# A change to a kernel

A Trainium2 kernel in Tile. Each change is traced through the code before it is run; then its result is given, and at the end why.

## The inputs

From the reference program:

~~~python
kernel_name = 'mk_cond_resid_d1_seqx_r2_c37050'
_drawn_inputs = setup_inputs
def setup_inputs(seed: int=0):
    np.random.seed(seed)
    _w = jnp.asarray
    def _rec_inputs():
        import jax
        import jax.numpy as jnp
        _rk = jax.random.key(seed)
        x = 7.22e-05 + 1 * jax.random.normal(jax.random.fold_in(_rk, 1), (8, 512, 1024), jnp.float32)
        _lenS = 512 - jax.random.randint(jax.random.fold_in(_rk, 7), (8,), 0, max(1, 512 // 4) + 1, jnp.int32)
        _lenS2 = 512 - jax.random.randint(jax.random.fold_in(_rk, 8), (8,), 0, max(1, 512 // 4) + 1, jnp.int32)
        cond_2048 = jax.random.bernoulli(jax.random.fold_in(_rk, 11), 0.5063, (8, 1024)).astype(jnp.float32)
        return (x, cond_2048)
    x, cond_2048 = _rec_inputs()
    def _L0_cond_setup():
        import jax, jax.numpy as jnp
        import numpy as np
        NH = 8
        NEG = -1e+30
        key = jax.random.key(seed)
        k1, k2, k3, k4 = jax.random.split(key, 4)
        B, D, T = (4, 512, 1024)
        x = jax.random.normal(k1, (B, D, T), dtype=jnp.float32)
        mask = jax.random.randint(k2, (B, T), 0, 2).astype(jnp.float32)
        lim = float(np.sqrt(6.0 / (D + D)))
        Wq = jax.random.uniform(k3, (D, D), dtype=jnp.float32, minval=-lim, maxval=lim)
        Wo = jax.random.uniform(k4, (D, D), dtype=jnp.float32, minval=-lim, maxval=lim)
        return {'x': x, 'mask': mask, 'Wq': Wq, 'Wo': Wo}
    _L0_cond_all = _L0_cond_setup()
    _L0_cond_in = {k: v for k, v in _L0_cond_all.items() if k in ('Wq', 'Wo')}
    del _L0_cond_all
    return {'x': x, 'cond_2048': cond_2048, 'L0_cond_Wq': _L0_cond_in['Wq'], 'L0_cond_Wo': _L0_cond_in['Wo']}
def setup_inputs(seed=0):
    import zlib
    import numpy as np
    out = dict(_drawn_inputs(seed))
    spreads = {}
    factors = {}
    for name, (base, spread) in spreads.items():
        noise = np.random.default_rng([zlib.crc32(name.encode()), seed]).standard_normal(out[name].shape)
        drawn = base * np.exp(spread * noise) if base else spread * noise
        out[name] = jnp.asarray(drawn.astype(out[name].dtype))
    for name, factor in factors.items():
        out[name] = (out[name] * factor).astype(out[name].dtype)
    return out
~~~

## The kernel

This version passes the check below. Parts that the changes do not touch are left out, as marked.

~~~python
import math
from collections import deque
from contextlib import ExitStack
import concourse.bass as bass
import concourse.tile as tile
from concourse import mybir
from concourse.masks import make_identity
from concourse._compat import with_exitstack
F32 = mybir.dt.float32
I32 = mybir.dt.int32
AF = mybir.ActivationFunctionType
ALU = mybir.AluOpType
AX = mybir.AxisListType
# ... lines 14 to 18 left out
Q = 32
ENGINES = [getattr(mybir.EngineType, e) for e in ("PE", "Activation", "DVE", "Pool", "SP")]
SHORT = 544
LONG = 576
TINY = 1e-26
@with_exitstack
def attention_of_all_tokens(ctx, tc, x, mask, out, ident, wqT, woT):
    nc = tc.nc
    B, D, T = x.shape
    P = 128
    DK = D // NH
    SCALE = 1.0 / math.sqrt(DK)
    ND = D // P
    NT = T // P
    NB = 512
    NN = T // NB
    G = NB // P
    A = P // Q
    sb = ctx.enter_context(tc.tile_pool(name="gsb", bufs=2))
    ps = ctx.enter_context(tc.tile_pool(name="gps", bufs=2, space=PSUM))
    dr = ctx.enter_context(tc.tile_pool(name="gdr", bufs=2, space=DRAM))
    def bank(name):
        return ps.tile([P, NB], F32, tag="t", name=name, bufs=4)
# ... lines 42 to 64 left out
    def prep_tasks(b, pr):
        nm = f"{b}_{pr}"
        qT = sb.tile([P, T], F32, tag="qT", name=f"qT_{nm}", bufs=1)
        def project(n):
            cols = slice(n * NB, (n + 1) * NB)
            pq = bank(f"pq_{nm}_{n}")
            for dc in range(ND):
                nc.tensor.matmul(
                    pq,
                    wqT[:, dc, pr * P : (pr + 1) * P],
                    xs[b][dc][:, cols],
                    start=(dc == 0),
                    stop=(dc == ND - 1),
                )
            nc.scalar.copy(qT[:, cols], pq)
            if n < NN - 1:
                return
            for h in range(2):
                rows = slice(h * DK, (h + 1) * DK)
                q2 = sb.tile([P, T], F32, tag="q2", name=f"q2_{nm}_{h}", bufs=3)
                nc.sync.dma_start(q2[0:DK, :], qT[rows, :])
                nc.sync.dma_start(q2[DK:P, 0:NB], qT[rows, NB:T])
                nc.sync.dma_start(q2[DK:P, NB:T], qT[rows, 0:NB])
                k2 = sb.tile([P, NB], F32, tag="k2", name=f"k2_{nm}_{h}", bufs=3)
                nc.gpsimd.tensor_tensor(k2, q2[:, 0:NB], ncs[b], ALU.mult)
                q2s[b, pr, h], k2s[b, pr, h] = q2, k2
        def values():
            v = sb.tile([P, T], F32, tag="v", name=f"v_{nm}", bufs=1)
            nc.vector.transpose(
                v.rearrange("p (j b) -> p b j", j=Q), qT.rearrange("p (b j) -> p b j", j=Q)
            )
            vds[b, pr] = dr.tile([P, T], F32, tag="vd", name=f"vd_{nm}", bufs=3)
            nc.sync.dma_start(vds[b, pr], v)
        return [lambda n=n: project(n) for n in range(NN)] + [values]
    vds = {}
    def spread(b, pr, h):
        if (b, pr) not in vds:
# ... lines 102 to 110 left out
    def scores(u):
        b, pr, h, c = u
        nm = "%d_%d_%d_%d" % u
        q2, k2 = q2s[b, pr, h], k2s[b, pr, h]
        s = ps.tile([P, T], F32, tag="s", name=f"s_{nm}")
        for r in range(2):
            at = (c * P + r * NB) % T
            nc.tensor.matmul(
                s[:, r * NB : (r + 1) * NB],
                q2[r * DK : (r + 1) * DK, at : at + P],
# ... lines 121 to 136 left out
    def turn(u):
        b, pr, h, c = u
        nc.vector.transpose(
            rs[b, pr, h][:, :, c, :], es.pop(u).rearrange("p (b j) -> p b j", j=Q)
        )
    def invert(head):
        ris[head] = sb.tile([P, NT], F32, tag="ri", name="ri_%d_%d_%d" % head)
        nc.vector.reciprocal(ris[head], sums.pop(head))
    def shares(head):
        b, pr, h = head
        nm = "%d_%d_%d" % head
        ri = ris.pop(head)
        pt = bank(f"pr_{nm}")
        nc.tensor.transpose(pt[:NT, :P], ri, ident)
        rt = sb.tile([NT, P], F32, tag="rt", name=f"rt_{nm}")
        nc.scalar.copy(rt, pt[:NT, :P])
# ... lines 153 to 160 left out
    def attend(head, part):
        b, pr, h = head
        nm = "%d_%d_%d" % head
        v4, r = v4s[head], rs[head]
        if part == 0:
            avs[head] = [bank(f"av_{nm}_{a}") for a in range(A)]
# ... lines 167 to 190 left out
        for a in range(A):
            for m in range(2):
                nc.scalar.copy(
# ... lines 194 to 206 left out
        if h == 1 and pr == ND - 1:
            outs.extend(lambda ec=ec, n=n: output(b, ec, n) for n in range(NN) for ec in range(ND))
    def output(b, ec, n):
        nm = f"{b}_{ec}_{n}"
        cols = slice(n * NB, (n + 1) * NB)
        xr = sb.tile([P, NB], F32, tag="xr", name=f"xr_{nm}")
        nc.sync.dma_start(xr, x[b, ec * P : (ec + 1) * P, cols])
        po = bank(f"po_{nm}")
        for dc in range(ND):
            nc.tensor.matmul(
                po,
                woT[:, dc, ec * P : (ec + 1) * P],
# ... lines 219 to 223 left out
        nc.scalar.copy(o, po)
# ... lines 225 to 229 left out
    with tc.manual_schedule():
# ... lines 231 to 237 left out
        for i in range(len(heads) + 1):
            head = heads[i] if i < len(heads) else None
            before = heads[i - 1] if i else None
            if head:
# ... lines 242 to 246 left out
                elif pr == ND - 2 and b + 1 < B:
                    load_batch(b + 1)
                    load_mask(b + 1)
            for s in range(NT // 2):
# ... lines 251 to 258 left out
                if s in (1, 2) and before:
                    attend(before, s - 1)
                    if s == 2 and order.index(before[:2]) + 1 < len(order):
                        spread(*order[order.index(before[:2]) + 1], before[2])
# ... lines 263 to 267 left out
                if s == 0 and before:
                    shares(before)
        while outs:
            outs.popleft()()
def attention_of_kept_tokens(ctx, tc, x, mask, wq, wo, out, ident, wqT, woT, verdict, flag):
    nc = tc.nc
    B, D, T = x.shape
    P = 128
    DK = D // NH
    SCALE = 1.0 / math.sqrt(DK)
    ND = D // P
    NT = T // P
    NB = 512
    NN = T // NB
    G = NB // P
    A = P // Q
    NQ = 4
    NC = -(-LONG // P)
    LAST = NC - 1
    LP = LAST * P
    W = NC * P
    assert LP < SHORT < LONG == LP + DK and DK == P // 2
    NK = KH = END = 0
    sizes, places = [], []
    def fit_to(n):
        nonlocal NK, KH, END
        NK, KH, END = n, n // 2, n - LP
        assert DK % END == 0
        sizes[:] = [P] * LAST + [END]
        places[:] = [slice(END + c * P, END + (c + 1) * P) for c in range(LAST)] + [slice(0, END)]
    sb = ctx.enter_context(tc.tile_pool(name="fsb", bufs=2))
    ps = ctx.enter_context(tc.tile_pool(name="fps", bufs=2, space=PSUM))
    dr = ctx.enter_context(tc.tile_pool(name="fdr", bufs=2, space=DRAM))
    keep = ctx.enter_context(tc.tile_pool(name="keep", bufs=1))
# ... lines 302 to 305 left out
    key = keep.tile([P, NC], F32, name="key")
# ... lines 307 to 310 left out
    pads = keep.tile([P, B, NC], F32, name="pads")
    pens = keep.tile([P, B, NC], F32, name="pens")
    low = keep.tile([P, 2, LAST], F32, name="low")
    lowest = keep.tile([P, DK], F32, name="lowest")
    sums = [keep.tile([P, 2, LAST], F32, name=f"sums_{i}") for i in range(2)]
# ... lines 316 to 320 left out
    half = keep.tile([P, NC], F32, name="half")
    middle = keep.tile([P, NC], F32, name="middle")
# ... lines 323 to 325 left out
    def bank(name, tag="t"):
        if shared["all"]:
            shared["n"] += 1
            tag = "ta"[shared["n"] % 2]
        return ps.tile([P, NB], F32, tag=tag, name=name, bufs=2)
# ... lines 331 to 346 left out
    def queries_of(b):
        parts[b] = sb.tile([P, KH], F32, tag="part", name=f"part_{b}")
        for r in range(2):
            rows = slice(r * DK, (r + 1) * DK)
            nc.gpsimd.tensor_scalar(
                parts[b][rows, :],
                count[rows, r * KH : (r + 1) * KH],
# ... lines 354 to 357 left out
    def turn_first(i):
        n = T // NQ
        r, at = divmod(i * n, NB)
        xt = sb.tile([P, 2, 2, KH], F32, tag="e", name=f"xt_0_{i}", bufs=6)
        xt = xt.rearrange("p a b k -> p (a b k)")[:, : n // Q * P].rearrange("p (k c) -> p k c", c=P)
        nc.vector.transpose(
            xt.rearrange("p k (d f) -> p k d f", d=ND),
            xs[0][r][:, :, at : at + n].rearrange("p d (k t) -> p k d t", t=Q),
        )
        for a in range(A):
            to = xds[0][i * n : (i + 1) * n, a * P : (a + 1) * P]
            queue = nc.gpsimd if a % 2 else nc.sync
            queue.dma_start(to.rearrange("(k t) c -> t k c", t=Q), xt[a * Q : (a + 1) * Q, :, :])
    def mean_first():
        xbars[0] = keep.tile([P, ND, NN], F32, name="xbar_0")
        for r in range(NN):
            nc.vector.tensor_reduce(xbars[0][:, :, r], xs[0][r], axis=AX.X, op=ALU.add)
    def warm(n, block):
        pt = bank("warm")
        for i in range(n):
            nc.tensor.transpose(pt[:, :P], block, ident)
    def search_first(rank):
        pr = ps.tile([P, 2, NB], F32, tag="s", name="ranks_0")
        for chunk in range(NT):
            r, at = divmod(chunk * P, NB)
            nc.tensor.matmul(
                pr[:, r, at : at + P],
                ident[: B * NT, chunk : chunk + 1].to_broadcast([B * NT, P]),
# ... lines 386 to 389 left out
        found = sb.tile([P, NC], F32, tag="found", name="found_0")
        source = keep.tile([P, NC], I32, name="source_0")
        searches[0] = None, found, source
        pr = pr.rearrange("p r t -> p (r t)")
        for i in range(NC):
# ... lines 395 to 404 left out
        _, found, source = searches[0]
        nc.vector.scalar_tensor_tensor(source, found, 0.5, middle, ALU.mult, ALU.add)
    def turn(b, i):
        n = T // NQ
        r, at = divmod(i * n, NB)
# ... lines 410 to 413 left out
        nc.vector.transpose(
            xt.rearrange("p k (d f) -> p k d f", d=ND),
            xs[b][r][:, :, at : at + n].rearrange("p d (k t) -> p k d t", t=Q),
        )
        def store():
            for a in range(A):
                to = xds[b][i * n : (i + 1) * n, a * P : (a + 1) * P]
                nc.sync.dma_start(
                    to.rearrange("(k t) c -> t k c", t=Q), xt[a * Q : (a + 1) * Q, :, :]
                )
        stores[1].append(store)
    def add_features(b, i):
        r, d = divmod(i, ND)
        if i == 0:
            xbars[b] = sb.tile([P, ND, NN], F32, tag="xbar", name=f"xbar_{b}")
        junk = sb.tile([P, NB], F32, tag="junka", name=f"junka_{b}_{i}", bufs=1)
        nc.scalar.activation(junk, xs[b][r][:, d, :], AF.Copy, accum_out=xbars[b][:, d, r : r + 1])
    def mean_of(b):
        total = sb.tile([P, ND], F32, tag="total", name=f"total_{b}")
        nc.vector.tensor_tensor(total, xbars[b][:, :, 0], xbars[b][:, :, 1], ALU.add)
        xmeans[b] = sb.tile([P, ND, A], F32, tag="mean", name=f"mean_{b}")
        nc.vector.tensor_tensor(
            xmeans[b],
            total.unsqueeze(2).to_broadcast([P, ND, A]),
            quadrant.unsqueeze(1).to_broadcast([P, ND, A]),
            ALU.mult,
        )
    def place_ranks(b):
        rank = sb.tile([P, T], F32, tag="rank", name=f"rank_{b}", bufs=1)
        found = sb.tile([P, NC], F32, tag="found", name=f"found_{b}")
        source = sb.tile([P, NC], I32, tag="source", name=f"source_{b}")
# ... lines 445 to 455 left out
        n = T - i * P
        nc.vector.tensor_scalar(
            junk[:, :n], rank[:, i * P :], key[:, col], 0.0, ALU.is_le, ALU.add, accum_out=found[:, col]
        )
        nc.vector.tensor_scalar(
            source[:, col], found[:, col], float(i * P), float(T), ALU.add, ALU.min
        )
    def gather(b, i):
        n = sizes[i]
        if i == 0:
            xins[b] = []
        xin = sb.tile([P, D], F32, tag="xin", name=f"xin_{b}_{i}", bufs=NC)
        nc.gpsimd.indirect_dma_start(
            out=xin[:n, :],
            out_offset=None,
            in_=xds[b],
# ... lines 472 to 481 stand in the diff
            )
        m = min(n, NK - 1 - i * P)
        (copy or nc.scalar.copy)(
# ... lines 485 to 507 stand in the diff
                wqT[:, d, pr * P : (pr + 1) * P],
                xcs[b][:, d, cols],
# ... lines 510 to 515 stand in the diff
            nc.scalar.copy(
# ... lines 517 to 537 stand in the diff
        nc.scalar.activation(sq, vs[pair], AF.Square)
        lengths = sb.tile([P, 2 * NC], F32, tag="len", name=f"len_{nm}")
        nc.vector.tensor_reduce(
            lengths,
            sq.rearrange("p c (h d) -> p (c h) d", h=2),
            axis=AX.X,
            op=ALU.add,
# ... lines 545 to 556 stand in the diff
    es, rbs, cTs, shares = {}, {}, {}, {}
    def scores(pair, c):
        qT, nm = qTs[pair], "%d_%d_%d" % (*pair, c)
        heads = [slice(h * DK, (h + 1) * DK) for h in range(2)]
        keys = slice(c * P, c * P + (P if c < LAST else DK))
        queries = [slice(hf * KH, (hf + 1) * KH) for hf in range(2)]
        bias = biases[pair][:, c : c + 1]
        if c < LAST:
            e = sb.tile([P, 2, 2, KH], F32, tag="e", name=f"e_{nm}", bufs=6)
            ss = [ps.tile([P, 2, NB], F32, tag="s", name=f"s_{nm}_{h}") for h in range(2)]
            for hf in range(2):
                for h in range(2):
                    for r in range(2):
                        nc.tensor.matmul(
                            ss[h][r * DK : (r + 1) * DK, hf, :KH],
                            qT[heads[h], c * P + r * DK : c * P + (r + 1) * DK],
                            qT[heads[h], queries[hf]],
# ... lines 574 to 576 left out
            for h in range(2):
                nc.scalar.activation(
                    e[:, :, h, :],
                    ss[h][:, :, :KH],
# ... lines 581 to 585 left out
        else:
            e = sb.tile([P, 1, 2, KH], F32, tag="el", name=f"el_{nm}")
            s = ps.tile([P, 2, NB], F32, tag="s", name=f"s_{nm}")
            for hf in range(2):
                to = slice(hf * DK, (hf + 1) * DK)
                for h in range(2):
                    nc.tensor.matmul(
                        s[to, h, :KH], qT[heads[h], keys], qT[heads[h], queries[hf]], start=True, stop=True
                    )
            nc.scalar.activation(e[:, 0, :, :], s[:, :, :KH], AF.Exp, bias=bias, scale=SCALE)
            share = sb.tile([P, LAST], F32, tag="share", name=f"share_{nm}")
            nc.scalar.activation(share, biases[pair][:, :LAST], AF.Exp)
            shares[pair] = share
        es[pair, c] = e
    def add_ends(pair):
        b, pr = pair
        e = es[pair, LAST]
        for h in range(2):
            junk = sb.tile([P, T], F32, tag="junk", name=f"junk_{b}_{pr}_{h}", bufs=1)
            nc.vector.tensor_tensor_reduce(
                junk[:, :KH], e[:, 0, h, :], parts[b], 1.0, 0.0, ALU.mult, ALU.add, ends[pr % 2][:, h : h + 1]
            )
    def weigh(pair, av, c, hf, first, last):
        v, e = vs[pair], es[pair, c]
        for h in range(2):
            head = slice(h * DK, (h + 1) * DK)
            keys = slice(0, P) if c < LAST else slice(hf * DK, (hf + 1) * DK)
            nc.tensor.matmul(
                av[head, :KH],
                v[keys, c, head],
                e[keys, hf if c < LAST else 0, h, :],
# ... lines 617 to 620 left out
    def weigh_quarters(pair, c, crossed):
        v, e = vs[pair], es[pair, c]
        for r in range(2):
            keys = slice(r * DK, (r + 1) * DK)
            hf = 1 - r if crossed else r
            for h in range(2):
                head = slice(h * DK, (h + 1) * DK)
                nc.tensor.matmul(
                    avs[pair][hf][head, :KH],
                    v[keys, c, head],
                    e[keys, hf, h, :],
                    start=(c == 0 and not crossed),
                    stop=(c == LAST - 1 and crossed),
                )
    def begin_attend(pair):
        nm = "%d_%d" % pair
        avs[pair] = [bank(f"av_{nm}_{hf}", "a") for hf in range(2)]
        for c in range(LAST // 2):
            weigh_quarters(pair, c, False)
    def go_on_attend(pair):
        for hf in range(2):
            weigh(pair, avs[pair][hf], LAST, hf, 0, LAST - 1)
        for c in range(LAST // 2, LAST):
            weigh_quarters(pair, c, False)
    def end_attend(pair):
        for c in range(LAST):
            weigh_quarters(pair, c, True)
        cTs[pair] = sb.tile([P, NK], F32, tag="cT", name="cT_%d_%d" % pair, bufs=ND + 3)
        for hf in range(2):
            nc.scalar.copy(cTs[pair][:, hf * KH : (hf + 1) * KH], avs[pair][hf][:, :KH])
    def attend(pair):
        nm = "%d_%d" % pair
        cTs[pair] = sb.tile([P, NK], F32, tag="cT", name=f"cT_{nm}", bufs=ND + 3)
        for hf in range(2):
            av = bank(f"av_{nm}_{hf}", "a")
            for c in range(NC):
                weigh(pair, av, c, hf, 0, LAST)
            nc.scalar.copy(cTs[pair][:, hf * KH : (hf + 1) * KH], av[:, :KH])
    def attend_last(pair):
        nm = "%d_%d" % pair
        inv = inverses(pair)
        cTs[pair] = sb.tile([P, NK], F32, tag="cT", name=f"cT_{nm}", bufs=ND + 3)
        for hf in range(2):
            cols = slice(hf * KH, (hf + 1) * KH)
            av = bank(f"av_{nm}_{hf}")
            for c in range(NC):
                weigh(pair, av, c, hf, 0, LAST)
                if hf == 0 and c == 1:
                    spread(pair, inv)
                    sum_last(pair)
            nc.vector.tensor_tensor(cTs[pair][:, cols], av[:, :KH], rbs[pair][:, cols], ALU.mult)
        nc.vector.tensor_copy(cTs[pair][:, NK - 1 : NK], qTs.pop(pair)[:, W - 1 : W])
    def spread(pair, inv):
        rb = rbs[pair] = sb.tile([P, W], F32, tag="rb", name="rb_%d_%d" % pair)
        for at, n in ((0, LAST), (LAST, 1)):
            pt = bank("rb_%d_%d" % (pair[1], at))
            for i in range(n):
                for h in range(2):
                    nc.tensor.matmul(
                        pt[h * DK : (h + 1) * DK, i * P : (i + 1) * P],
                        inv[:, h, at + i : at + i + 1].to_broadcast([P, DK]),
                        ident,
# ... lines 683 to 685 left out
            nc.scalar.copy(rb[:, at * P : (at + n) * P], pt[:, : n * P])
    def inverses(pair):
        b, pr = pair
        acc, ri = sums[pr % 2], ris[pr % 2]
        full = shares.pop(pair)
        nc.vector.scalar_tensor_tensor(
            full, full, lacks[:, b : b + 1], pads[:, b, :LAST], ALU.mult, ALU.add
        )
        nc.vector.tensor_tensor(acc, acc, full.unsqueeze(1).to_broadcast([P, 2, LAST]), ALU.add)
        nc.vector.tensor_tensor(low, low, acc, ALU.min)
        nc.vector.tensor_scalar(acc, acc, TINY, None, ALU.max)
        inv = ri[:, : 2 * NC].rearrange("p (h c) -> p h c", h=2)
        nc.vector.reciprocal(inv[:, :, :LAST], acc)
        nc.vector.tensor_scalar(inv[:, :, LAST], ends[pr % 2], pads[:, b, LAST:NC], None, ALU.add)
        return inv
    def invert(pair):
        b, pr = pair
# ... lines 703 to 706 left out
        row = dr.tile([2, NC, A, Q], F32, tag="row", name=f"row_{b}_{pr}")
        for a in range(A):
            nc.sync.dma_start(
                row[:, :, a, :].rearrange("h c j -> (h c) j"), rt[a * Q : a * Q + 2 * NC, :]
# ... lines 711 to 718 left out
    def sum_last(pair):
        rb = rbs[pair]
        end = rb[:, LP : LP + DK]
        nc.vector.tensor_tensor(end, end, rb[:, LP + DK : W], ALU.add)
        nc.vector.tensor_tensor(lowest, lowest, end, ALU.min)
        nc.vector.tensor_scalar(end, end, TINY, None, ALU.max)
        nc.vector.reciprocal(end, end)
    def contexts(pair):
        sum_last(pair)
        cT, rb = cTs[pair], rbs.pop(pair)
        nc.vector.tensor_tensor(cT, cT, rb[:, :NK], ALU.mult)
        nc.vector.tensor_copy(cT[:, NK - 1 : NK], qTs.pop(pair)[:, W - 1 : W])
    ods, gs, xrs = {}, {}, {}
    copies, rests = [], deque()
    def output(b, i, wait=False):
# ... lines 734 to 736 left out
        po = bank(f"po_{b}_{i}")
        parts = P // n
        w = D // parts
        for pr in range(ND):
            for k in range(parts):
                nc.tensor.matmul(
                    po[k * n : (k + 1) * n, :w],
                    cTs[b, pr][:, i * P : i * P + n],
                    woT[:, pr, k * w : (k + 1) * w],
# ... lines 746 to 748 left out
        def copy():
            oc = sb.tile([P, D], F32, tag="oc", name=f"oc_{b}_{i}", bufs=NC)
            nc.scalar.copy(oc[:, :w], po[:, :w])
            for k in range(parts):
                nc.gpsimd.dma_start(
                    ods[b][places[i], k * w : (k + 1) * w], oc[k * n : (k + 1) * n, :w]
                )
        if wait:
            copies.append(copy)
        else:
            copy()
    partials = {}
    def begin_output(b, i):
        n = sizes[i]
        po = bank(f"pa_{b}_{i}")
        for pr in range(ND - 1):
            nc.tensor.matmul(
                po[:n, :],
                cTs[b, pr][:, i * P : i * P + n],
                woT[:, pr, :],
# ... lines 769 to 771 left out
        pa = sb.tile([P, D], F32, tag="xin", name=f"pa_{b}_{i}", bufs=NC)
        nc.scalar.copy(pa[:n, :], po[:n, :])
        partials[i] = pa
    def end_output(b, i):
# ... lines 776 to 778 left out
        po = bank(f"po_{b}_{i}")
        nc.tensor.matmul(
            po[:n, :],
            cTs[b, ND - 1][:, i * P : i * P + n],
            woT[:, ND - 1, :],
# ... lines 784 to 786 left out
        oc = sb.tile([P, D], F32, tag="oc", name=f"oc_{b}_{i}", bufs=NC)
# ... lines 788 to 800 left out
            xrs[b] = sb.tile([P, D // Q, T // A], F32, tag="xr", name=f"xr_{b}", bufs=1)
        nc.sync.dma_start(xrs[b][a * Q : (a + 1) * Q, :, :], in_blocks(x[b])[a])
    def finish_blocks(b, i):
        o = sb.tile([P, D // Q, Q], F32, tag="o", name=f"o_{b}_{i}", bufs=2)
        nc.vector.transpose(o.rearrange("p k t -> p (k t)"), gs[b, i])
        xr = xrs[b]
        to = xr[:, :, i * Q : (i + 1) * Q]
        nc.vector.tensor_tensor(to, o, to, ALU.add)
        n = NT if b + 2 < B else G
        if (i + 1) % n == 0:
            cols = slice((i + 1 - n) * Q, (i + 1) * Q)
            def store(a):
                nc.sync.dma_start(
                    in_blocks(out[b])[a][:, :, cols], xr[a * Q : (a + 1) * Q, :, cols]
                )
            for a in range(A):
                if n == NT:
                    rests.append(lambda a=a: store(a))
                else:
                    stores[0].append(lambda a=a: store(a))
    def fetch_last(b):
        for i in range(NT):
            tag, bufs = ("xin", NC) if i < NC else ("g", NT)
            g = sb.tile([P, D], F32, tag=tag, name=f"g_{b}_{i}", bufs=bufs)
            rows = min(NK, END + (i + 1) * P)
            nc.gpsimd.indirect_dma_start(
# ... lines 827 to 829 left out
                in_offset=bass.IndirectOffsetOnAxis(ap=origin[:, b, i : i + 1], axis=0),
            )
            gs[b, i] = g
    def keep_step(pair, c):
        step = sb.tile([1, 1], F32, tag="step", name="step_%d_%d_%d" % (*pair, c))
        nc.gpsimd.tensor_copy(step, es[pair, c][0:1, 0, 0, 0:1])
    def fetch(b, i):
        g = sb.tile([P, D], F32, tag="g", name=f"g_{b}_{i}", bufs=NT)
        nc.gpsimd.indirect_dma_start(
            out=g,
            out_offset=None,
            in_=ods[b],
            in_offset=bass.IndirectOffsetOnAxis(ap=block_origin[:, b, i : i + 1], axis=0),
        )
        gs[b, i] = g
    def finish_tokens(b, i):
        r, at = divmod(i * P, NB)
        xr = xs[b][r][:, :, at : at + P]
        pt = bank(f"o_{b}_{i}")
        for d in range(ND):
            nc.tensor.transpose(pt[:, d * P : (d + 1) * P], gs[b, i][:, d::ND], ident)
        nc.vector.tensor_tensor(xr, pt.rearrange("p (d t) -> p d t", d=ND), xr, ALU.add)
        nc.scalar.dma_start(
            out[b, :, i * P : (i + 1) * P].rearrange("(p d) t -> p d t", d=ND), xr
        )
    def issue_stores():
        for store in stores[1]:
            store()
        stores[1] = stores[0]
        stores[0] = []
    pairs = [(b, pr) for b in range(B) for pr in range(ND)]
    def slots_of(p):
        b, pr = pairs[p]
        todo = [[] for _ in range(NC)]
        before = pairs[p - 1] if 0 < p < len(pairs) - 1 else None
        behind = pairs[p + 1] if p + 1 < len(pairs) else None
        ahead = pairs[p + 2] if p + 2 < len(pairs) else None
        def do(k, f, *args):
# ... lines 868 to 909 stand in the diff
            for i in {1: (1, LAST), 2: (2,), 3: (3,)}[pr]:
                do(3, output, b - 1, i, True)
        if p + 1 == len(pairs):
            for i in range(NC):
                do((1, 1, 2, 3, 4)[i], begin_output, b, i)
        return todo
    def load_weights(w, nm, queue=None):
        ws = []
        for e in range(ND):
            t = sb.tile([P, D], F32, tag="g", name=f"{nm}_{e}", bufs=NT)
            (queue or nc.sync).dma_start(t, w[e * P : (e + 1) * P, :])
            ws.append(t)
        return ws
    def order_columns(e, copy):
        t = sb.tile([P, D], F32, tag="g", name=f"wq_in_order_{e}", bufs=NT)
        copy(
            t.rearrange("p (a d f) -> p a d f", a=A, d=ND),
# ... lines 927 to 934 stand in the diff
            )
        (copy or nc.scalar.copy)(wT[:, d, :], pt)
    def early(n):
        fit_to(n)
        BC = B * NT
        mrow = keep.tile([BC, P], F32, name="mrow")
        nc.sync.dma_start(mrow, mask.rearrange("b (c p) -> (b c) p", p=P))
        load_batch(0)
        make_identity(nc, ident)
        nc.gpsimd.memset(zero, 0.0)
        ones = keep.tile([P, P], F32, name="ones")
        nc.gpsimd.memset(ones, 1.0)
        upto = keep.tile([P, P], F32, name="upto")
        before = keep.tile([BC, B, NT], F32, name="before")
        same = keep.tile([BC, B], F32, name="same")
        def where(t, src, pattern, op, base, mult):
            nc.gpsimd.affine_select(
# ... lines 952 to 956 left out
        nc.gpsimd.tensor_copy(before, same.unsqueeze(2).to_broadcast([BC, B, NT]))
        where(before, before, [[NT, B], [1, NT]], ALU.is_gt, 0, -1)
        nc.gpsimd.iota(
            key, pattern=[[P, NC]], base=0, channel_multiplier=1, allow_small_or_imprecise_dtypes=True
# ... lines 961 to 969 left out
        nc.gpsimd.iota(
            middle, pattern=[[P // 2, NC]], base=T // 2, channel_multiplier=0, allow_small_or_imprecise_dtypes=True
# ... lines 972 to 976 left out
        nc.vector.tensor_reduce(
            quadrant, ident.rearrange("p (a f) -> p a f", a=A), axis=AX.X, op=ALU.add
        )
        nc.vector.tensor_reduce(
            within, ident.rearrange("p (a f) -> p f a", a=A), axis=AX.X, op=ALU.add
# ... lines 982 to 985 left out
        nc.vector.tensor_reduce(totals[:, 0:1], mrow, axis=AX.X, op=ALU.add)
        nc.vector.tensor_tensor(odd, mrow, mrow, ALU.mult)
        nc.vector.tensor_tensor(odd, odd, mrow, ALU.not_equal)
        nc.vector.tensor_reduce(totals[:, 1:2], odd, axis=AX.X, op=ALU.add)
        nc.vector.tensor_copy(spread, totals.unsqueeze(2).to_broadcast([BC, 2, P]))
        warm(7, ident)
        pt = bank("mcol_t")
        nc.tensor.transpose(pt[:, :BC], mrow, ident[:BC, :BC])
        warm(6, ident)
        mcol = keep.tile([P, BC], F32, name="mcol")
        nc.scalar.copy(mcol, pt[:, :BC])
        pr = bank("rank_t")
        nc.tensor.matmul(pr[:BC, :P], mcol, upto, start=True, stop=False)
        nc.tensor.matmul(
            pr[:BC, :P], before.rearrange("p b c -> p (b c)"), spread[:, 0, :], start=False, stop=True
        )
        pk = bank("kept_t")
# ... lines 1003 to 1005 left out
        nc.scalar.copy(rank, pr[:BC, :P])
# ... lines 1007 to 1011 left out
        nc.vector.tensor_reduce(most[:, 0:1], kept, axis=AX.X, op=ALU.max)
# ... lines 1013 to 1017 left out
        for e in range(ND):
            nc.sync.dma_start(woT[:, e, :], wq[e * P : (e + 1) * P, :])
# ... lines 1020 to 1022 left out
        nc.vector.tensor_scalar(key[DK:P, LAST:NC], key[DK:P, LAST:NC], float(-DK), None, ALU.add)
# ... lines 1024 to 1029 left out
        warm(16, woT[:, 0, 0:P])
        for e in range(ND):
            order_columns(e, nc.vector.tensor_copy if e % 2 else nc.scalar.copy)
        for d in range(ND):
            turn_weights(wqT, "wq", d, nc.vector.tensor_copy if d % 2 else nc.scalar.copy)
        warm(20, weights["wq"][ND - 1][:, 0:P])
    def place_all():
        BC = B * NT
# ... lines 1038 to 1044 left out
    def turn_places():
        BC = B * NT
        pt = bank("home_t")
        nc.tensor.transpose(pt[:, :BC], homes[0], ident[:BC, :BC])
        nc.vector.tensor_copy(placed, pt[:, :BC].rearrange("p (b c) -> p b c", c=NT))
        nc.vector.tensor_copy(origin, placed)
    def late(n):
        nc.vector.tensor_scalar(lacks, kept, float(-NK), None, ALU.add)
        for i in range(NC):
            gather(0, i)
        queries_of(0)
        for qT in rings:
            nc.gpsimd.memset(qT[:, NK - 1 : NK], 0.0)
        load_batch(1, nc.gpsimd)
        load_ranks(1, nc.gpsimd)
        put_mean(0)
        for i in range(NC):
            collect(0, i, nc.vector.tensor_copy if i % 2 else nc.scalar.copy)
        weights["wo"] = load_weights(wo, "wo", nc.gpsimd)
        for hf in range(2):
            project(pairs[0], hf)
        values(pairs[0])
        lengths_of(pairs[0])
        for hf in range(2):
            project(pairs[1], hf)
        order = [LAST, *range(LAST)]
        bias_of(pairs[0])
# ... lines 1072 to 1078 stand in the diff
        GATHER_LATER = {(1, 4): (0, 1, 2), (2, 0): (3,), (2, 1): (4,)}
        FETCH = {
            (0, 2): (0,),
            (0, 3): (1,),
            (0, 4): (2,),
            (1, 0): (3,),
            (1, 1): (4,),
            (1, 2): (5,),
            (2, 0): (6,),
            (2, 1): (7,),
        }
        FINISH = {
            (0, 4): (0,),
            (1, 0): (1,),
            (1, 1): (2,),
            (1, 2): (3,),
            (1, 3): (4, 5),
            (2, 2): (6,),
            (2, 3): (7,),
# ... lines 1098 to 1107 stand in the diff
            todo = slots_of(p)
            for k, c in enumerate(order):
                scores(pair, c)
                if k == 0:
                    for copy in copies:
                        copy()
                    copies.clear()
                if k == 1:
                    add_ends(pair)
                if k == 0 and before:
                    if p + 1 < len(pairs):
                        invert(before)
                    else:
                        inv = inverses(before)
                if p + 1 == len(pairs):
                    if k == 1:
                        spread(before, inv)
# ... lines 1125 to 1150 stand in the diff
                        load_piece(b + 2, i)
                    if pr == 1 and k == 4:
                        load_ranks(b + 2)
                    for i in SEARCH.get((pr, k), ()):
                        search(b + 2, i)
                if b > 1 and (pr, k) == (0, 0):
                    load_rest(b - 2, A - 1)
# ... lines 1158 to 1171 stand in the diff
                    turn_places()
                if p == ND - 1 and k < 2:
                    place_blocks(k)
                if b > 1:
                    for i in (FINISH if b + 1 < B else FINISH_SOON).get((pr, k), ()):
                        finish_blocks(b - 2, i)
                if b + 1 == B:
                    for i in FINISH_LAST.get((pr, k), ()):
                        finish_blocks(b - 1, i)
                issue_stores()
                if rests:
                    rests.popleft()()
            if p == 0:
                shared["all"] = False
            if p + 2 < len(pairs):
                begin_attend(pair)
            elif p + 2 == len(pairs):
                attend(pair)
                shared["all"] = True
        if n == SHORT:
            tc.mark_branch_hint_location("again", "LikelyTaken", engines=ENGINES)
        last = pairs[-1]
# ... lines 1194 to 1201 stand in the diff
            worst[:, 0:1], low.rearrange("p h c -> p (h c)"), axis=AX.X, op=ALU.min
        )
        nc.vector.tensor_reduce(worst[:, 1:2], lowest, axis=AX.X, op=ALU.min)
        nc.vector.tensor_tensor(worst[:, 0:1], worst[:, 0:1], worst[:, 1:2], ALU.min)
        pt = bank("worst_t")
        nc.tensor.transpose(pt[:1, :P], worst[:, 0:1], ident)
        one = sb.tile([1, 1], F32, tag="one", name="one")
        nc.vector.tensor_reduce(one, pt[:1, :P], axis=AX.X, op=ALU.min)
        nc.vector.tensor_scalar(one, one, TINY, None, ALU.is_lt)
        nc.vector.tensor_copy(flag, one)
        issue_stores()
        fetch_last(B - 1)
        for i in range(NT):
            finish_tokens(B - 1, i)
    return early, late
@with_exitstack
def turn_all_weights(ctx, tc, weights, ident):
    nc = tc.nc
    P, ND, D = weights[0][1].shape
    sb = ctx.enter_context(tc.tile_pool(name="wsb", bufs=2 * ND))
    ps = ctx.enter_context(tc.tile_pool(name="wps", bufs=2, space=PSUM))
    for k, (w, wT) in enumerate(weights):
# ... lines 1224 to 1228 left out
        for d in range(ND):
            pt = ps.tile([P, D], F32, tag="wt", name=f"wt_{k}_{d}")
            for e in range(ND):
                nc.tensor.transpose(
                    pt[:, e * P : (e + 1) * P], rows[e][:, d * P : (d + 1) * P], ident
                )
            nc.scalar.copy(wT[:, d, :], pt)
@with_exitstack
def kernel_body(
# ... lines 1238 to 1242 left out
    wo: bass.AP,
    out: bass.AP,
):
    nc = tc.nc
    B, D, T = x.shape
    P = 128
    ND = D // P
    const = ctx.enter_context(tc.tile_pool(name="const", bufs=1))
    ident = const.tile([P, P], F32, name="ident")
    wqT = const.tile([P, ND, D], F32, name="wqT")
    woT = const.tile([P, ND, D], F32, name="woT")
    verdict = const.tile([P, 1], I32, name="verdict")
    flag = const.tile([1, 1], I32, name="flag")
    def kept_tokens(n):
        with ExitStack() as pools:
            early, late = attention_of_kept_tokens(
                pools, tc, x, mask, wq, wo, out, ident, wqT, woT, verdict, flag
# ... lines 1260 to 1263 left out
            with tc.If(fit < n):
                with tc.manual_schedule():
                    late(n)
    kept_tokens(SHORT)
    again = nc.values_load(flag[0:1, 0:1], min_val=0, max_val=1)
    with tc.If(again > 0, label="again"):
        kept_tokens(LONG)
        again = nc.values_load(flag[0:1, 0:1], min_val=0, max_val=1)
        with tc.If(again > 0):
            turn_all_weights(tc, [(wq, wqT), (wo, woT)], ident)
            attention_of_all_tokens(tc, x, mask, out, ident, wqT, woT)
_INS = ['x', 'cond_2048', 'L0_cond_Wq', 'L0_cond_Wo']
_OUTS = [((8, 512, 1024), 'float32')]
def kernel(**inputs):
# ... lines 1278 to 1284 left out
    for name in _INS:
        a = _np.ascontiguousarray(inputs[name])
        arrays[f"in_{name}_dram"] = a
        args.append(nc.dram_tensor(f"in_{name}_dram", a.shape, _mybir.dt.from_np(a.dtype), kind="ExternalInput").ap())
    for i, (shape, dtype) in enumerate(_OUTS):
        dt = _mybir.dt.from_np(_np.dtype(dtype))
        args.append(nc.dram_tensor(f"out_{i}_dram", shape, dt, kind="ExternalOutput").ap())
# ... lines 1292 to 1296 left out
~~~

## The check

Each version is built for the chip and then run in the instruction-level simulator with its race detector on. The run must end, and the outputs must be finite and agree with the reference within bounds. A version can fail by a data race, a semaphore race, a deadlock, NaN or inf, wrong values, a read of memory that it has not written, or a refusal by the build. The simulator fills memory that was never written with NaN and refuses most reads of bytes that still belong to an earlier tile. Tile gives a tile its slot at its first write; tiles of one tag take their slots in the order in which the code first writes them, while other ready work may be reordered; a deadlock over slots is found when the kernel is built.

## Change 1, to the kernel above

~~~diff
--- before.py
+++ after.py
@@ -472,10 +472,10 @@
             in_offset=bass.IndirectOffsetOnAxis(ap=searches[b][2][:n, i : i + 1], axis=0),
         )
         xins[b].append(xin)
-    def collect(b, i, copy=None):
+    def collect(b, i, copy=None, tag="t"):
         n = sizes[i]
         xin = xins[b][i]
-        pt = bank(f"xc_{b}_{i}")
+        pt = bank(f"xc_{b}_{i}", tag)
         for d in range(ND):
             nc.tensor.transpose(
                 pt[:, d * n : (d + 1) * n], xin[:n, d * P : (d + 1) * P], ident[:n, :n]
@@ -485,23 +485,24 @@
             xcs[b][:, :, i * P : i * P + m],
             pt[:, : ND * n].rearrange("p (d n) -> p d n", d=ND)[:, :, :m],
         )
-    def put_mean(b):
+    def put_mean(b, pm=None):
         xcs[b] = sb.tile([P, ND, NK], F32, tag="xc", name=f"xc_{b}", bufs=1)
-        pm = bank(f"mean_{b}")
+        if pm is None:
+            pm = bank(f"mean_{b}")
         for d in range(ND):
             nc.tensor.matmul(
                 pm[d * Q : (d + 1) * Q, :A], within, xmeans[b][:, d, :], start=True, stop=True
             )
         nc.vector.tensor_scalar(xcs[b][:, :, NK - 1], pm[:, :A], 1.0 / T, None, ALU.mult)
     qTs, vs, tops, biases = {}, {}, {}, {}
-    def project(pair, hf):
+    def project(pair, hf, beside=None, tag="t"):
         b, pr = pair
         nm = f"{b}_{pr}"
         if hf == 0:
             qTs[pair] = rings[pr % 4]
         qT = qTs[pair]
         cols = slice(hf * KH, (hf + 1) * KH)
-        pq = bank(f"pq_{nm}_{hf}")
+        pq = bank(f"pq_{nm}_{hf}", tag)
         for d in range(ND):
             nc.tensor.matmul(
                 pq[:, :KH],
@@ -510,6 +511,8 @@
                 start=(d == 0),
                 stop=(d == ND - 1),
             )
+        if beside:
+            beside(pq[:, KH : KH + P])
         n = KH - hf
         nc.scalar.copy(qT[:, hf * KH : hf * KH + n], pq[:, :n])
         if hf == 1:
@@ -517,21 +520,25 @@
                 qT[:, NK:W].rearrange("p (r k) -> p r k", k=END),
                 pq[:, KH - END : KH].unsqueeze(1).to_broadcast([P, (W - NK) // END, END]),
             )
-    def values(pair):
+    turned, topped = {}, {}
+    def turn_values(pair, end=None):
         nm = "%d_%d" % pair
         qT = qTs[pair]
-        v = sb.tile([P, NC, P], F32, tag="v", name=f"v_{nm}", bufs=4)
-        for at, n in ((0, LAST), (LAST, 1)):
-            pt = bank(f"v_{nm}_{at}")
-            for i in range(n):
-                c = at + i
-                nc.tensor.transpose(
-                    pt[:, i * P : (i + 1) * P], qT[:, c * P : (c + 1) * P], ident
-                )
-            nc.scalar.copy(
-                v[:, at : at + n, :], pt[:, : n * P].rearrange("p (c d) -> p c d", d=P)
-            )
-        vs[pair] = v
+        pt = bank(f"v_{nm}")
+        if end is None:
+            end = bank(f"ve_{nm}")[:, :P]
+        for c in range(NC):
+            to = pt[:, c * P : (c + 1) * P] if c < LAST else end
+            nc.tensor.transpose(to, qT[:, c * P : (c + 1) * P], ident)
+        turned[pair] = pt, end
+    def copy_values(pair):
+        pt, end = turned.pop(pair)
+        v = vs[pair] = sb.tile([P, NC, P], F32, tag="v", name="v_%d_%d" % pair, bufs=4)
+        nc.scalar.copy(v[:, LAST, :], end)
+        nc.scalar.copy(v[:, :LAST, :], pt.rearrange("p (c d) -> p c d", d=P))
+    def values(pair):
+        turn_values(pair)
+        copy_values(pair)
     def lengths_of(pair):
         nm = "%d_%d" % pair
         sq = sb.tile([P, NC, P], F32, tag="sq", name=f"sq_{nm}", bufs=1)
@@ -545,12 +552,15 @@
         )
         tops[pair] = sb.tile([P, 1], F32, tag="top", name=f"top_{nm}")
         nc.vector.tensor_reduce(tops[pair], lengths, axis=AX.X, op=ALU.max)
+    def turn_top(pair, to):
+        nc.tensor.transpose(to, tops.pop(pair).to_broadcast([P, P]), ident)
+        topped[pair] = to
     def bias_of(pair):
         b, pr = pair
-        pt = bank(f"top_{b}_{pr}")
-        nc.tensor.transpose(pt[:, :P], tops.pop(pair).to_broadcast([P, P]), ident)
+        if pair not in topped:
+            turn_top(pair, bank(f"top_{b}_{pr}")[:, :P])
         m = sb.tile([P, 1], F32, tag="m", name=f"m_{b}_{pr}")
-        nc.vector.tensor_reduce(m, pt[:, :P], axis=AX.X, op=ALU.max)
+        nc.vector.tensor_reduce(m, topped.pop(pair), axis=AX.X, op=ALU.max)
         nc.vector.tensor_scalar(m, m, -SCALE, None, ALU.mult)
         biases[pair] = sb.tile([P, NC], F32, tag="bias", name=f"bias_{b}_{pr}")
         nc.vector.tensor_scalar(biases[pair], pens[:, b, :], m, None, ALU.add)
@@ -868,42 +878,68 @@
             todo[k].append(lambda: f(*args))
         late = p == 2
         new = pr == 2 and b + 1 < B
+        by_vector = nc.vector.tensor_copy
+        def project_with_values():
+            project(ahead, 0, lambda end: turn_values(behind, end))
+            copy_values(behind)
+        def mean_with_values():
+            pt = bank(f"mean_{b + 1}")
+            turn_values(behind, pt[:, KH : KH + P])
+            put_mean(b + 1, pt)
+            copy_values(behind)
+        def project_with_top(hf, tag="t"):
+            project(ahead, hf, lambda to: turn_top(behind, to), tag)
+            bias_of(behind)
         if before:
             do(0, go_on_attend, before)
-        if new and not late:
-            do(1, put_mean, b + 1)
-            do(1, collect, b + 1, 0, nc.vector.tensor_copy)
-        if ahead and not new:
+        if p == 0:
+            do(0, values, behind)
+            do(1, lengths_of, behind)
             do(1, project, ahead, 0)
-        if behind:
-            do(0 if p == 0 else 1, values, behind)
-            do(1 if p == 0 else 2, lengths_of, behind)
-        if before:
+            do(2, project, ahead, 1)
+            do(3, bias_of, behind)
+        elif late:
+            do(1, values, behind)
+            do(2, lengths_of, behind)
             do(2, end_attend, before)
-        if new and late:
             do(2, put_mean, b + 1)
             do(2, collect, b + 1, 0)
+            do(3, bias_of, behind)
+            do(3, collect, b + 1, 1, by_vector, "a")
+            do(3, collect, b + 1, 2, None, "a")
+            do(4, collect, b + 1, 3, by_vector)
+            do(4, collect, b + 1, 4)
+            for hf in range(2):
+                do(4, project, ahead, hf, None, "a")
         elif new:
-            for i in (1, 2):
-                do(2, collect, b + 1, i)
-        if ahead and not new:
-            do(2 if p == 0 else 3, project, ahead, 1)
-        if behind:
+            do(1, mean_with_values)
+            do(2, end_attend, before)
+            do(2, collect, b + 1, 0, by_vector)
+            do(2, collect, b + 1, 1)
+            do(2, lengths_of, behind)
+            do(3, collect, b + 1, 2, by_vector, "a")
+            do(3, collect, b + 1, 3, by_vector, "a")
+            do(3, collect, b + 1, 4, by_vector)
+            do(3, project_with_top, 0)
+            do(3, project, ahead, 1, None, "a")
+        elif ahead:
+            do(1, project_with_values)
+            do(2, lengths_of, behind)
+            do(2, end_attend, before)
+            do(3, project_with_top, 1)
+        elif behind:
+            do(1, output, b - 1, LAST - 1)
+            do(1, values, behind)
+            do(2, lengths_of, behind)
+            do(2, end_attend, before)
             do(3, bias_of, behind)
-        if new:
-            k = 4 if late else 3
-            for i in (1, 2) if late else ():
-                do(3, collect, b + 1, i)
-            for i in (3, 4):
-                do(k, collect, b + 1, i, nc.vector.tensor_copy)
-            for hf in range(2):
-                do(k, project, ahead, hf)
+            do(3, output, b - 1, LAST)
         if p == ND - 1:
             for d in range(ND):
-                do(3 + d // 2, turn_weights, woT, "wo", d)
+                do(3 + d // 2, turn_weights, woT, "wo", d, None, "at"[d // 2])
         if pr == 1 and b + 1 == B:
-            for i in range(NC):
-                do((3, 3, 4, 4, 4)[i], output, b - 1, i)
+            for i in range(LAST - 1):
+                do((3, 3, 4)[i], output, b - 1, i)
         elif pr > 0 and 0 < b < B - 1:
             if pr == 1:
                 do(3, output, b - 1, 0)
@@ -927,8 +963,8 @@
             woT[:, e, :].rearrange("p (a f d) -> p a d f", a=A, d=ND),
         )
         weights.setdefault("wq", {})[e] = t
-    def turn_weights(wT, nm, d, copy=None):
-        pt = bank(f"{nm}_t{d}")
+    def turn_weights(wT, nm, d, copy=None, tag="t"):
+        pt = bank(f"{nm}_t{d}", tag)
         for e in range(ND):
             nc.tensor.transpose(
                 pt[:, e * P : (e + 1) * P], weights[nm][e][:, d * P : (d + 1) * P], ident
@@ -1072,7 +1108,7 @@
         TURN = [(3, 1), (3, 3), (0, 0), (0, 2)]
         LOAD = {(1, 3): (0, 1), (1, 4): (2, 3), (2, 0): (4,), (2, 1): (5,), (2, 2): (6,), (2, 3): (7,)}
         TURN_LATER = [(0, 2), (0, 4), (1, 0), (1, 1)]
-        FEATURES = {k: k - 1 for k in range(1, NC)}
+        FEATURES = {1: (0,), 2: (1,), 3: (2, 3)}
         SEARCH = {(2, 1): (0,), (2, 2): (1,), (2, 3): (2,), (2, 4): (3,), (3, 0): (4,)}
         LATER = {(1, 1): (0,), (1, 2): (1,), (1, 3): (2, 3), (1, 4): (4,)}
         GATHER = {(1, 3): (0, 1), (1, 4): (2, 3, 4)}
@@ -1098,10 +1134,10 @@
         }
         FETCH_SOON = {**FETCH, (1, 3): (6,), (1, 4): (7,), (2, 0): (), (2, 1): ()}
         FINISH_SOON = {**FINISH, (1, 4): (6, 7), (2, 2): (), (2, 3): ()}
-        FETCH_LAST = {(2, k): (k,) for k in range(NC)} | {(3, k): (NC + k,) for k in range(NT - NC)}
-        FINISH_LAST = {(3, 3): (0, 1), (3, 4): (2, 3, 4)}
+        FETCH_LAST = {(2, 4): (0, 1, 2), (3, 0): (3, 4, 5), (3, 1): (6, 7)}
+        FINISH_LAST = {(3, 1): (0, 1, 2), (3, 2): (3, 4, 5), (3, 3): (6, 7)}
         REST = {(3, 2): (0,), (3, 3): (1,), (3, 4): (2,)}
-        REST_LAST = {(2, 3): (0,), (2, 4): (1,), (3, 0): (2,), (3, 1): (3,)}
+        REST_LAST = {(2, 2): (0,), (2, 3): (1,), (2, 4): (2,), (3, 0): (3,)}
         for p, pair in enumerate(pairs):
             b, pr = pair
             before = pairs[p - 1] if p else None
@@ -1125,26 +1161,34 @@
                         contexts(before)
                 elif k == 4 and before:
                     contexts(before)
+                for i in (GATHER if b else GATHER_LATER).get((pr, k), ()) if b + 1 < B else ():
+                    keep_step(pair, c)
+                    gather(b + 1, i)
+                if b > 1:
+                    for i in (FETCH if b + 1 < B else FETCH_SOON).get((pr, k), ()):
+                        keep_step(pair, c)
+                        fetch(b - 2, i)
+                if b + 1 == B:
+                    for i in FETCH_LAST.get((pr, k), ()):
+                        keep_step(pair, c)
+                        fetch(b - 1, i)
                 for task in todo[k]:
                     task()
                 if b + 1 < B:
                     at = TURN if b else TURN_LATER
                     if pr < 2 and (pr, k) in at:
                         turn(b + 1, at.index((pr, k)))
-                    if k and (pr == 1 or p == 0):
-                        add_features(b + 1, pr * G + FEATURES[k])
+                    for i in FEATURES.get(k, ()) if pr == 1 or p == 0 else ():
+                        add_features(b + 1, pr * G + i)
                     if pr == 1 and k == 4:
                         mean_of(b + 1)
                     for i in () if b else LATER.get((pr, k), ()):
                         search(b + 1, i)
                     if pr == 0 and k == 1:
                         queries_of(b + 1)
-                    for i in (GATHER if b else GATHER_LATER).get((pr, k), ()):
-                        keep_step(pair, c)
-                        gather(b + 1, i)
                 if b + 2 < B:
-                    if pr == 3 and k:
-                        add_features(b + 2, FEATURES[k])
+                    for i in FEATURES.get(k, ()) if pr == 3 else ():
+                        add_features(b + 2, i)
                     if pr == 3 and (pr, k) in TURN:
                         turn(b + 2, TURN.index((pr, k)))
                     for i in LOAD.get((pr, k), ()):
@@ -1158,14 +1202,6 @@
                 if b > 0:
                     for i in (REST if b + 1 < B else REST_LAST).get((pr, k), ()):
                         load_rest(b - 1, i)
-                if b > 1:
-                    for i in (FETCH if b + 1 < B else FETCH_SOON).get((pr, k), ()):
-                        keep_step(pair, c)
-                        fetch(b - 2, i)
-                if b + 1 == B:
-                    for i in FETCH_LAST.get((pr, k), ()):
-                        keep_step(pair, c)
-                        fetch(b - 1, i)
                 if p == 0 and k == 1:
                     place_all()
                 if p == 1 and k == 4:
@@ -1194,8 +1230,6 @@
         attend_last(last)
         for i in (0, LAST, *range(1, LAST)):
             end_output(B - 1, i)
-        for i in range(5, NT):
-            finish_blocks(B - 2, i)
         issue_stores()
         worst = sb.tile([P, 2], F32, tag="worst", name="worst")
         nc.vector.tensor_reduce(
~~~

### Trace

1. Hunks in order.
 - `collect`, `project`, `turn_weights`: a `tag` argument picks PSUM tag "t" or "a" (two banks each).
 - `put_mean`: may take a bank `pm` from outside.
 - `project`: `beside` writes columns KH..KH+P of `pq`.
 - `values`: split into `turn_values` and `copy_values`. `bias_of`: `turn_top` split off.
 - `slots_of`: new task order; two outputs of batch 6 move to pair (7,2); tag "a" from slot 3.
 - FEATURES regrouped. FETCH_LAST, FINISH_LAST and REST_LAST moved (tiles "g", "xr").
 - Loop: gathers and fetches move ahead of the tasks. Tail: `finish_blocks(B - 2, 5..7)` removed.

2. Does the `beside` strip fit in the bank? SHORT: KH = 272, so columns 272..399 of 512. LONG: 288..415. It is disjoint from columns 0..KH-1. The transpose comes after the last matmul of the group (`stop=(d == ND - 1)`). The Trainium skill's PSUM page says a first-matmul flag clears bits over the whole bank, not data, so the finished product survives. The same holds in `mean_with_values`: transposes at 272..399 come first, and the mean matmuls with `start=True` then clear bits only. Nothing accumulates later in the strip. Closed.

3. Tag "t" has two banks: can `project_with_values` need three? `pq` takes one and `bank(f"v_{nm}")` the other; `end` is given, so `ve` is not allocated. `qT` is copied, then `copy_values` frees both. `mean_with_values` likewise uses `mean` plus `v`. `project_with_top` uses one. Closed.

4. Tag "a": `begin_attend` holds both banks from the end of pair p to `end_attend(before)` in slot 2 of p+1. The new "a" users sit in slot 3 or 4: collects at (2,3), `project(ahead, 1, None, "a")`, late projects in slot 4, `turn_weights` d = 0,1 in slot 3 ("at"[0] = "a") and d = 2,3 in slot 4 ("t"). All follow the `end_attend` of the same pair and precede the next `begin_attend`. Closed.

5. Names: `turned` and `topped` are filled by `turn_values` and `turn_top` before their pops. With p = 3 (pr 3), `project_with_values` runs in slot 1, `lengths_of` in slot 2 sets `tops`, and `project_with_top(1)` in slot 3 pops it. In the `new` branch `lengths_of` is slot 2, `project_with_top(0)` slot 3. At p = 0 `bias_of(behind)` is in slot 3 after `lengths_of` in slot 0. The bias is present for the next pair's scores.

6. `put_mean` writes `xc` (one buffer) in slot 1 of pr 2. Its last reader in batch b is the projection of (b,3), done in slot 3 of pr 1. Batch b+1 is projected only after collects 0..4. Copies are on VectorE or ScalarE, both legal on PSUM.

7. Gathers moved forward. For b = 0, `gather(1, 0..2)` at (1,4) needs search 0..2, issued at (1,1)..(1,3); i = 4 at (2,1) needs search 4 from (1,4). The last turn at (1,1) appends to `stores[1]`, issued in that same k. `keep_step` reads `es[pair, c]`, whose scores are issued first in the k. Closed.

8. Outputs of batch 6 under b = 7: i = 0,1,2 at (1,3),(1,3),(1,4); i = 3 in slot 1 and i = 4 in slot 3 of (7,2). FETCH_LAST starts at (2,4), after all five. cT has 7 buffers: (6,0..3), (7,0), (7,1), (7,2) make seven; (7,3) comes after the outputs. Tag "g": batch 5's eight tiles are finished by (1,4). FINISH_LAST at (3,1), (3,2), (3,3) follows the fetches at (2,4), (3,0), (3,1), so the removed tail loop is covered.

9. Now `xr`, `tag="xr", bufs=1`. REST_LAST now begins `(2, 2): (0,)`, formerly (2,3). Is `xr_5` free by then? At b = 7, `finish_blocks(5, i)` follows FINISH_SOON, last `(1, 4): (6, 7)`. In `finish_blocks`, `n = NT if b + 2 < B else G`: 5 + 2 < 8, so n = 8. At i = 7 four stores go into `rests`, each reading a quarter of `xr_5`.

10. The drain is `if rests: rests.popleft()()`, once at the end of each k. Batch 4's stores have long gone (ended at b = 6, (3,1)). Pops:
 - end of (1,4): a = 0
 - end of (2,0): a = 1
 - end of (2,1): a = 2
 - end of (2,2): a = 3
 `load_rest(6, 0)` is issued at (2,2) in the `if b > 0` block, which stands before FINISH, `issue_stores` and the pop. So the first write into `xr_6` is coded one store ahead of the last read of `xr_5`.

11. Does the allocation happen with that call? The line `xrs[b] = sb.tile(... tag="xr" ..., bufs=1)` stands under an omitted condition, but `xr_6` must exist for the next line, `nc.sync.dma_start(xrs[b][a * Q : (a + 1) * Q, :, :], ...)`. That write needs the only slot, which is released only after every access to `xr_5`, including store a = 3. That store is also `nc.sync.dma_start`, coded later on the same queue. In program order SP stands at the load, waiting for a store behind it: a cycle.

12. Is another trip arranged the same way? For b = 2..6 the finish ends at (2,3), pops fall at (2,3), (2,4), (3,0), (3,1), and REST starts at (3,2): the first k after the fourth pop. The old REST_LAST at (2,3) likewise came just after (2,2). The new one is one k short. For b = 7 alone the bound is broken.

13. Could reordering lift store a = 3 above the load? Its data are ready and it does not depend on the load. `late(n)` runs inside `tc.manual_schedule()`, and the code spaces stores by hand, which points to issue in code order. The builder's treatment is not printed, so some doubt stays.

14. Ranking: PSUM strips, tags, gathers and fetches close. The one open fault is the `xr` slot: the load of `xr_6` coded before the last store of `xr_5`, both on SP with one buffer. It does not depend on the data. Forecast: a slot deadlock found when the kernel is built; a pass remains only if the builder may issue that store ahead of the load.

Verdict before the run: it deadlocks (chance of passing: 17 in 100).

### Result

The version deadlocked.

~~~text
DeadlockException: Deadlock detected!
Tile xr_6_7302 (needed by I-7303, InstDMACopy from kernel.py::812) is waiting for a slot of tag 'xr' of pool 'fsb' (bufs=1); all of that tag's slots are held by xr_5_6700.
If the tiles on a line above must be live at the same time, raise bufs= for their tag or give some of them another tag.
  line 1326, in kernel: with _tile.TileContext(nc) as tc:
~~~

## Trying a fix

Step 10 found this fault: the changed `REST_LAST` first writes `xr_6` at (2, 2), before that k pops the last store of `xr_5`. With bufs=1, I-7303, the DMA of kernel.py::812, waits for the slot that xr_5_6700 holds.

~~~diff
--- before.py
+++ after.py
@@ -1138,5 +1138,5 @@
         FINISH_LAST = {(3, 1): (0, 1, 2), (3, 2): (3, 4, 5), (3, 3): (6, 7)}
         REST = {(3, 2): (0,), (3, 3): (1,), (3, 4): (2,)}
-        REST_LAST = {(2, 2): (0,), (2, 3): (1,), (2, 4): (2,), (3, 0): (3,)}
+        REST_LAST = {(2, 3): (0, 1), (2, 4): (2,), (3, 0): (3,)}
         for p, pair in enumerate(pairs):
             b, pr = pair
~~~

The fourth store of `xr_5` is now coded at the end of (2, 2), and the first load of `xr_6` follows at (2, 3). All four quarters are still loaded by (3, 0), before `FINISH_LAST` starts at (3, 1). No tile or byte is added. The remaining risk is a second fault in the new tag "a" uses or the moved fetches, hidden by the deadlock; the printed counts for those close, so a pass is likely. Chance of passing: 83 in 100.

The patched version passed the check.

The run confirms that starting the `xr_6` loads at (2, 3) removes the slot deadlock and that no second fault was behind it; the patched version was not run on a chip. The patch cures the fault for the check. It gives up only the first quarter's place at (2, 2), so two loads now share (2, 3), while the other three keep the places that the change gave them.

## Why change 1 failed

Two rules decide the case: as stated with the check, a tile gets its slot at its first write, and inside `tc.manual_schedule()`, where `late(n)` runs, each engine issues its instructions in code order, so on SP the load of `xr_6` stands ahead of the last store of `xr_5`. With `bufs=1` in the code, the slot is free only after the last use of the previous tile. Before the change, `REST_LAST` began at (2, 3), one k after the fourth pop of `rests`, so every read of the old tile was coded before the new write.

On a chip. The build stops while the instructions are being ordered, so no program exists and nothing reaches a chip.

The trace in hindsight. Steps 9 to 12 decided it, and their pop count recounts correctly. Step 5 has a slip: at p = 0 `lengths_of` is queued in slot 1, by `do(1, lengths_of, behind)`, not in slot 0; it still precedes `bias_of` in slot 3. Step 6 has another: "`put_mean` writes `xc` (one buffer) in slot 1 of pr 2" fails at p = 2, where `do(2, put_mean, b + 1)` makes it slot 2; its conclusion holds there too, since the projections of (0, 3) are queued in slots 1 and 3 of p = 1. Step 11 leaned on a left-out condition and step 13 on a guess about the builder; the result settles both, since the new tile does wait for the old one and no reordering rescued it. The other moves, in PSUM tags, gathers and fetches, stand unchanged in the patched version.

To carry over. When a change moves the first write of a tile earlier, find the tile whose slot it must take, with `bufs=1` the previous tile of the tag. Count the deferred uses of that tile one by one, here one `rests` pop per k. Where the code's order is kept, as it was here, check that the last use is coded before the new write, including the order of calls within that same k.
